# A change to a kernel

A Trainium2 kernel in raw Bass. Each change is traced through the code before it is run; then its result is given, and at the end why.

## The inputs

From the reference program:

~~~python
kernel_name = 'mk_flamingo_gated_d4_seqx_r8_0c566b'
~~~

The reference program's inputs, by name, type and shape:

~~~text
x: float32 [4, 512, 128]
ctx_1024: float32 [4, 32, 128]
mask_1x1xSxS2_ik0: int32 [1, 1, 512, 32]
g_xattn: float32 [4]
g_ffn: float32 [4]
L0_xattn_Wq: float32 [128, 128]
L0_xattn_bq: float32 [128]
L0_xattn_Aq: float32 [8, 128]
L0_xattn_Bq: float32 [128, 8]
L0_xattn_Wk: float32 [128, 128]
L0_xattn_bk: float32 [128]
L0_xattn_Ak: float32 [8, 128]
L0_xattn_Bk: float32 [128, 8]
L0_xattn_Wv: float32 [128, 128]
L0_xattn_bv: float32 [128]
L0_xattn_Av: float32 [8, 128]
L0_xattn_Bv: float32 [128, 8]
L0_xattn_Wo: float32 [128, 128]
L0_xattn_bo: float32 [128]
L0_xattn_Ao: float32 [8, 128]
L0_xattn_Bo: float32 [128, 8]
L0_ffn_gate_w: float32 [32, 128]
L0_ffn_gate_bias: float32 [32]
L0_ffn_expert_gate: float32 [32, 64, 128]
L0_ffn_expert_up: float32 [32, 64, 128]
L0_ffn_expert_down: float32 [32, 128, 64]
L0_ffn_shared_gate: float32 [128, 128]
L0_ffn_shared_up: float32 [128, 128]
L0_ffn_shared_down: float32 [128, 128]
L1_xattn_Wq: float32 [128, 128]
L1_xattn_bq: float32 [128]
L1_xattn_Wk: float32 [128, 128]
L1_xattn_bk: float32 [128]
L1_xattn_Wv: float32 [128, 128]
L1_xattn_bv: float32 [128]
L1_xattn_Wo: float32 [128, 128]
L1_xattn_bo: float32 [128]
L1_ffn_router_w: float32 [8, 128]
L1_ffn_w_fc: float32 [8, 128, 512]
L1_ffn_b_fc: float32 [8, 512]
L1_ffn_w_proj: float32 [8, 512, 128]
L1_ffn_b_proj: float32 [8, 128]
L2_xattn_weight: float32 [128, 128]
L2_xattn_kp_w: float32 [128, 128]
L2_xattn_kp_b: float32 [128]
L2_ffn_gate_w: bfloat16 [32, 128]
L2_ffn_bias: float32 [32]
L2_ffn_W1: bfloat16 [32, 128, 64]
L2_ffn_W3: bfloat16 [32, 128, 64]
L2_ffn_W2: bfloat16 [32, 64, 128]
L2_ffn_sw1: bfloat16 [64, 128]
L2_ffn_sw3: bfloat16 [64, 128]
L2_ffn_sw2: bfloat16 [128, 64]
L3_xattn_Wk: float32 [128, 128]
L3_xattn_Wv: float32 [128, 128]
L3_xattn_bv: float32 [128]
L3_xattn_Wq: float32 [128, 128]
L3_xattn_bq: float32 [128]
L3_xattn_Wo: float32 [128, 128]
L3_xattn_bo: float32 [128]
L3_ffn_router_w: float32 [128, 16]
L3_ffn_expert_bias: float32 [16]
L3_ffn_shared_w1: float32 [1, 128, 512]
L3_ffn_shared_w2: float32 [1, 128, 512]
L3_ffn_shared_w3: float32 [1, 512, 128]
L3_ffn_routed_w1: float32 [16, 128, 128]
L3_ffn_routed_w2: float32 [16, 128, 128]
L3_ffn_routed_w3: float32 [16, 128, 128]
~~~

## The kernel

This version passes the check below. Parts that the changes do not touch are left out, as marked.

~~~python
from contextlib import ExitStack
import concourse.bass as bass
import numpy as np
from concourse import mybir
F32 = mybir.dt.float32
F32R = mybir.dt.float32r
BF16 = mybir.dt.bfloat16
I32 = mybir.dt.int32
ALU = mybir.AluOpType
ACT = mybir.ActivationFunctionType
AX = mybir.AxisListType.X
B, S, D = 4, 512, 128
TB = S // 128
KEYS = 32
HEADS, DK = 16, 8
# ... lines 16 to 19 left out
N_EXP = [32, 8, 32, 16]
# ... lines 21 to 28 left out
C_ID, C_HEAD, C_TRI, C_SEL, C_SEL16, C_SEL8, C_DFT = 0, 128, 144, 272, 304, 320, 328
FWD_RE_E, FWD_IM_E, FWD_RE_O, FWD_IM_O, W_IM_E, W_RE_E2, INV_RE_E, INV_IM_E, INV_RE_O, INV_IM_O = 0, 2, 4, 6, 8, 9, 10, 12, 14, 16
N_DFT = 18
C_ALL = C_DFT + N_DFT * 128
# ... lines 33 to 61 left out
    def link(self, ins):
        self.n += 1
        ins.then_inc(self.sem, 1)
        self.eng.wait_ge(self.sem, self.n)
def build(nc, a, out, stages=8):
    with ExitStack() as ctx:
        def sb(name, shape, dt=F32):
            return ctx.enter_context(nc.sbuf_tensor(name, shape, dt))
        def sem(name):
            return ctx.enter_context(nc.semaphore(name))
        psum = ctx.enter_context(nc.psum_tensor("psum", [128, 8, 512], F32))
        bank = [psum[:, i, :] for i in range(8)]
        G, U, W, ACC, T = bank[0:2], bank[2:4], bank[4:6], bank[6], bank[7]
        const = sb("const", [128, C_ALL])
        ident = const[:, C_ID:C_ID + 128]
        headmask = const[:, C_HEAD:C_HEAD + HEADS]
# ... lines 78 to 81 left out
        ones_row = sb("ones_row", [1, 128])
# ... lines 83 to 87 left out
        xn = sb("xn", [128, B * TB, D])
        xt = sb("xt", [128, 2, S])
# ... lines 90 to 96 left out
        hb = sb("hb", [128, 4, 512])
# ... lines 98 to 100 left out
        wk = sb("wk", [128, 6, 512])
        g_all = sb("g_all", [128, 8])
        tg = sb("tg", [128, 8])
# ... lines 104 to 109 left out
        bcol = sb("bcol", [128, 9])
# ... lines 111 to 117 left out
        mask_add = sb("mask_add", [128, TB, KEYS], BF16)
        anykeep = sb("anykeep", [128, TB])
        stats = sb("stats", [128, TB, 6])
        mv = sb("mv", [128, TB, 2])
        veps = sb("veps", [128, TB])
        rstd = sb("rstd", [128, TB])
# ... lines 124 to 131 stand in the diff
        t8 = sb("t8", [128, TB, 8])
# ... lines 133 to 147 left out
        d_x = [sem(f"d_x{b}") for b in range(B)]
# ... lines 149 to 156 stand in the diff
        wk_flat = wk[:, :, :].rearrange("p a c -> p (a c)")
        KEYS0 = KEYS + S
        p0 = [wk_flat[:, 0:544], wk_flat[:, 544:1088]]
        pt0 = [wk_flat[:, 1088:1600], wk_flat[:, 1600:2112]]
# ... lines 161 to 166 stand in the diff
        ctx_nat = hb[:, 2, 0:128]
        kpw_nat = hb[:, 3, 0:128]
# ... lines 169 to 179 left out
        early = const[:, C_DFT:]
        v0c = early[0:KEYS, 0:512].rearrange("p (b d) -> p b d", b=B)
# ... lines 182 to 188 stand in the diff
            return t[:, :].rearrange("p (k c) -> p k c", k=4)
# ... lines 190 to 219 left out
        QN = {l: quads_nat(l) for l in (1, 2, 3)}
        QBASE = {1: NQ0, 2: NQ0 + len(QN[1]), 3: NQ0 + len(QN[1]) + len(QN[2])}
# ... lines 222 to 233 left out
        def quad(r):
# ... lines 235 to 238 left out
            layer = 1 if r < QBASE[2] else 2 if r < QBASE[3] else 3
# ... lines 240 to 245 stand in the diff
            return CB[l] + b * NC[l] + c
        def softmax_num(l, b):
            return b if l == 1 else 16 + b
# ... lines 249 to 254 stand in the diff
                return None
# ... lines 256 to 259 left out
        def _(sp):
# ... lines 261 to 267 stand in the diff
                sp.dma_start(x[:, TB * b:TB * b + TB, :], a["x"][b].rearrange("(k p) d -> p k d", p=128)).then_inc(d_x[b], 16)
            for r in range(NQ):
                if r == QBASE[2]:
                    sp.wait_ge(q["x_done"], min(12, 4 * stages))
# ... lines 272 to 274 left out
                dst = stage[:, r % 2, :]
# ... lines 276 to 280 left out
                if layer == 2:
                    dst = dst.bitcast(BF16)[:, 0:512]
                src = QL0[r][0] if layer == 0 else QN[layer][r - QBASE[layer]][0]
                if len(src.shape) == 3:
                    dst = dst.rearrange("p (c i) -> p c i", c=src.shape[1])
# ... lines 286 to 318 left out
        def _(pool):
# ... lines 320 to 336 left out
            def rsqrt(n):
                pool.wait_ge(q["veps_set"], n + 1)
                pool.tensor_tensor(rstd[:, :], veps[:, :], neghalf[:, :], ALU.pow).then_inc(q["rstd_set"], 1)
            def split_low(r):
# ... lines 341 to 343 left out
                    pool.sem_inc(q["stage_used"], 1)
                    return
                src = stage[:, r % 2, :].rearrange("p (c h) -> p c h", c=4)
                pool.tensor_tensor(wb_lo[:, slot:slot + 4, :], src, wb_hi[:, slot:slot + 4, :].bitcast(F32),
                                   ALU.subtract).then_inc(q["stage_used"], 1)
            def low(l, b, c):
                k = knum(l, b, c)
# ... lines 351 to 374 stand in the diff
                    pool.tensor_copy(wa_hi[:, 48:51, :], sw_t[:, :, :]).then_inc(q["shared2"], 1)
                for b in range(B):
                    for c in range(NC[l]):
# ... lines 378 to 383 stand in the diff
        @block.scalar
        def _(act):
            for dst, src in SMALL:
                act.dma_start(dst, src).then_inc(d_small, 16)
# ... lines 388 to 390 left out
            act.activation(rw_hi[:, :], rw[:, :], ACT.Copy).then_inc(q["prep_act"], 1)
            def weights0(r):
                act.wait_ge(q["l0w_ps"], r + 1)
                slot, n, _ = quad(r)
# ... lines 395 to 404 stand in the diff
                i = softmax_num(l, b)
# ... lines 406 to 427 stand in the diff
                act.activation(xt_hi[:, b % 2, :], T[:, :], ACT.Copy).then_inc(q["xhi_done"], 1)
            def pre_score(l, b):
                act.wait_ge(q["logits_ps"], fnum(l, b))
                E = N_EXP[l]
                src = T[:, 0:TB * E].rearrange("p (k e) -> p k e", k=TB)
                if l == 1:
                    act.wait_ge(q["rsm_sub"], b + 1)
                    act.activation(rt[:, :, 0:E], rt[:, :, 0:E], ACT.Exp).then_inc(q["score_done"], 1)
                else:
                    act.activation(rt[:, :, 0:E], src, ACT.Sigmoid).then_inc(q["score_done"], 1)
            def pre_comb(l, b):
                rows = 3 * N_EXP[l]
                act.wait_ge(q["combt_ps"], fnum(l, b))
                act.activation(comb_t[0:rows, b % 2, :], T[:, :].bitcast(BF16)[0:rows, 0:S], ACT.Copy).then_inc(q["combt_done"], 1)
            def unit(l, b, c):
# ... lines 443 to 446 left out
                if l == 1:
                    act.activation(hb[:, k % 4, :], bank[k % 4][:, :], ACT.Gelu_apprx_tanh,
                                   bias=bfc[:, c:c + 1]).then_inc(q["sg_done"], 1)
# ... lines 450 to 491 left out
            for s in range(stages):
                l = s // 2
                if s == 0:
# ... lines 495 to 498 left out
                    for i in range(16):
# ... lines 500 to 502 left out
                        if i < 12:
                            if i % 4 == 0:
                                xf(0, i // 4 + 1)
# ... lines 506 to 512 stand in the diff
                            softmax_exp(l, b)
                        if b >= 1:
                            prob_t(l, b - 1)
                        if b + 2 < B and b + 2 >= 2:
# ... lines 517 to 534 stand in the diff
                    for i in range(5):
                        act.wait_ge(q["w_ps"], i + 1)
                        act.activation(wk[:, i, :], bank[1 + i][:, :], ACT.Copy).then_inc(q["w_sb"], 1)
                    for i in range(2):
# ... lines 539 to 546 stand in the diff
                            unit(l, b, c)
# ... lines 548 to 553 left out
                            if b + 1 < B:
                                if c == XHI_AT:
                                    pre_x(l, b + 1)
                                if c == SCORE_AT:
# ... lines 558 to 563 stand in the diff
                    high(l, B - 1, NC[l] - 1)
                    out_t(l, B - 1)
        @block.tensor
        def _(pe):
            t_uses = [0]
# ... lines 569 to 572 left out
            def mm(o, l, r, start, stop):
                return pe.matmul(o, l, r, start=start, stop=stop, skip_group_check=True)
# ... lines 575 to 578 left out
            b0, b1, b2, b3, b4, b5 = [bank[i] for i in range(6)]
            for j, src in enumerate((wnat[:, 0, :], wnat[:, 1, :], ctx_nat, wnat[:, 3, :])):
                last = pe.transpose(b0[:, 128 * j:128 * j + 128], src, ident)
            last.then_inc(q["prep_ps"], 1)
# ... lines 583 to 590 stand in the diff
            last.then_inc(q["prep_ps"], 1)
            pe.transpose(b4[:, 0:32], rw_nat[0:32, 0, :], ident[0:32, 0:32])
# ... lines 593 to 625 left out
            for r in range(NQ0):
# ... lines 627 to 631 left out
                last.then_inc(q["l0w_ps"], 1)
            pe.wait_ge(q["l0w_lo"], NQ0)
            def xt_in(s, b):
# ... lines 635 to 641 stand in the diff
                n = KW[l]
# ... lines 643 to 660 left out
            def values(l, b):
# ... lines 662 to 664 left out
                if b >= 2:
                    pe.wait_ge(q["x_done"], 4 * (2 * l) + b - 1)
                v = v3
# ... lines 668 to 718 stand in the diff
                use_t()
                E, off = N_EXP[l], (0, 32, 40, 72)[l]
                for k in range(TB):
                    o = T[:, E * k:E * k + E]
                    hi, lo = (t[:, b % 2, 128 * k:128 * k + 128] for t in (xt_hi, xt_lo))
                    rh, rl = rw_hi[:, off:off + E], rw_lo[:, off:off + E]
                    mm(o, lo, rl, True, False)
                    mm(o, lo, rh, False, False)
                    mm(o, hi, rl, False, False)
                    last = mm(o, hi, rh, False, True)
                last.then_inc(q["logits_ps"], 1)
# ... lines 730 to 735 left out
            def comb_in(l, b):
                rows = 3 * N_EXP[l]
# ... lines 738 to 780 left out
            def down(l, b, c):
# ... lines 782 to 784 left out
# ... lines 785 to 790 stand in the diff
                pe.wait_ge(q["hlo_done"], k + 1)
                mm(ACC[:, :], wh[:, s, :], h_hi[:, k % 3, :], c == 0 and l != 1, False)
# ... lines 793 to 842 left out
            for s in range(stages):
                l = s // 2
                if s == 0:
# ... lines 846 to 849 left out
                    for i in range(16):
# ... lines 851 to 855 left out
                        if i < 12:
                            if i % 4 == 0:
                                xt_in(0, i // 4 + 1)
                            else:
# ... lines 860 to 868 stand in the diff
                            xt_in(s, b + 2)
                            xf_base[(s, b + 2)] = t_uses[0]
# ... lines 871 to 873 left out
                        if b >= 1:
# ... lines 875 to 889 stand in the diff
# ... lines 890 to 907 left out
                else:
                    def pre(b, part):
# ... lines 910 to 913 left out
                        elif part == 2 and l == 2:
# ... lines 915 to 921 stand in the diff
# ... lines 922 to 924 left out
                    for b in range(B):
                        for c in range(NC[l]):
# ... lines 927 to 932 left out
                            if b + 1 < B:
# ... lines 934 to 939 stand in the diff
# ... lines 940 to 944 left out
            dve.tensor_copy(w0t[:, 1, :], bank[0][:, 128:256]).then_inc(ps, 1)
            dve.tensor_copy(ctxt, bank[0][:, 256:384]).then_inc(ps, 1)
# ... lines 947 to 952 stand in the diff
            dve.tensor_copy(bfc[:, :], bank[4][:, 128:160]).then_inc(ps, 1)
            dve.tensor_copy(bcol[:, :], bank[4][:, 160:169]).then_inc(ps, 1)
# ... lines 955 to 961 left out
            dve.scalar_tensor_tensor(w0, cols4(bank[6]), 2.0, w0t, ALU.mult, ALU.add).then_inc(ps, 1)
# ... lines 963 to 968 stand in the diff
            dve.tensor_tensor(v0row, bank[7][0:1, 128:256], bo[:, 0, :], ALU.add).then_inc(ps, 1)
            dve.tensor_scalar(kt1[:, 0, :], bank[7][:, 256:384], bcol[:, 4:5], None, ALU.add).then_inc(ps, 1)
            dve.tensor_scalar(kt1[:, 1, :], bank[7][:, 384:512], bcol[:, 5:6], None, ALU.add).then_inc(ps, 1)
# ... lines 972 to 976 left out
            sc = D ** -0.5
# ... lines 978 to 999 left out
                dve.sem_inc(q["stage_used"], 1)
            def norm(s, b):
                moments(s, b)
                scale_rows(s, b)
            def moments(s, b):
                if 4 * s + b:
                    dve.wait_ge(q["ln_done"], 4 * s + b)
                if s == 0:
                    dve.wait_ge(d_x[b], 16)
                else:
                    dve.wait_ge(q["x_done"], 4 * (s - 1) + b + 1)
                for k in range(TB):
                    last = dve.bn_stats(stats[:, k, :], x[:, TB * b + k, :])
                link(last)
                for k in range(TB):
                    last = dve.bn_aggr(mv[:, k, :], stats[:, k, :])
                link(last)
# ... lines 1017 to 1053 stand in the diff
            def lo_x(l, b):
                dve.wait_ge(q["xhi_done"], fnum(l, b))
                dve.tensor_tensor(xt_lo[:, b % 2, :], T[:, :], xt_hi[:, b % 2, :].bitcast(F32), ALU.subtract).then_inc(q["xlo_done"], 1)
                dve.wait_ge(q["xlo_done"], fnum(l, b))
                dve.sem_inc(q["T_free"], 1)
# ... lines 1059 to 1070 left out
            def route_shift(l, b):
                if l == 1:
                    E = N_EXP[l]
                    s_ = rt[:, :, 0:E]
                    dve.wait_ge(q["logits_ps"], fnum(l, b))
                    src = T[:, 0:TB * E].rearrange("p (k e) -> p k e", k=TB)
                    link(dve.tensor_reduce(wsum[:, :], src, AX, ALU.max))
                    dve.tensor_tensor(s_, src, wsum[:, :].unsqueeze(2).broadcast_to([128, TB, E]), ALU.subtract).then_inc(q["rsm_sub"], 1)
            def route(l, b):
                for part in (route_scores, route_groups, route_top, route_weigh):
                    part(l, b)
            def route_scores(l, b):
                E = N_EXP[l]
                s_ = rt[:, :, 0:E]
                c_ = ch[:, :, 0:E]
                if fnum(l, b) > 1:
                    dve.wait_ge(q["comb_done"], fnum(l, b) - 1)
                if l == 1:
                    dve.wait_ge(q["score_done"], fnum(l, b))
                    dve.sem_inc(q["T_free"], 1)
                    link(dve.tensor_reduce(wsum[:, :], s_, AX, ALU.add))
                    link(dve.reciprocal(wrec[:, :], wsum[:, :]))
                    link(dve.tensor_tensor(c_, s_, wrec[:, :].unsqueeze(2).broadcast_to([128, TB, E]), ALU.mult))
                    s_ = c_
                else:
                    dve.wait_ge(q["score_done"], fnum(l, b))
                    dve.sem_inc(q["T_free"], 1)
                    off = {0: 0, 2: 32, 3: 64}[l]
                    link(dve.tensor_tensor(c_, s_, rb[:, off:off + E].unsqueeze(1).broadcast_to([128, TB, E]), ALU.add))
# ... lines 1100 to 1124 left out
            def route_top(l, b):
                top(ch, N_EXP[l], TOP_K[l], mr)
            def route_weigh(l, b):
                E = N_EXP[l]
# ... lines 1129 to 1150 left out
            def route_end(l, b):
                E = N_EXP[l]
                m_, w_ = selm[:, :, 0:E], wsel[:, :, 0:E]
                if l == 2:
                    dve.wait_ge(q["cum_ps"], b + 1)
                    cum = T[:, 0:128].rearrange("p (k e) -> p k e", k=TB)
                    link(dve.tensor_scalar(m_, cum, CAPACITY + 0.5, None, ALU.is_lt))
                    dve.sem_inc(q["T_free"], 1)
                    link(dve.tensor_tensor(w_, w_, m_, ALU.mult))
                for j in range(2):
                    link(dve.tensor_copy(chl[:, :, E * j:E * j + E], w_))
                    rest = w_ if j == 0 else chl[:, :, 2 * E:3 * E]
                    last = dve.tensor_tensor(rest, w_, chl[:, :, E * j:E * j + E], ALU.subtract)
                    if j == 0:
                        link(last)
                last.then_inc(q["comb_done"], 1)
            def combt_free(l, b):
                dve.wait_ge(q["combt_done"], fnum(l, b))
                dve.sem_inc(q["T_free"], 1)
# ... lines 1170 to 1175 left out
                    dve.tensor_tensor(h, h, W[(k // 4) % 2][:, :], ALU.mult).then_inc(q["h_done"], 1)
# ... lines 1177 to 1180 left out
                    dve.tensor_tensor(h, h, W[k % 2][:, :], ALU.mult).then_inc(q["h_done"], 1)
                else:
                    dve.tensor_tensor(h, h, U[k % 2][:, :], ALU.mult).then_inc(q["h_done"], 1)
# ... lines 1184 to 1187 left out
            def probs0_out(i):
# ... lines 1189 to 1191 left out
                dve.tensor_copy(pt0[i % 2], W[i % 2][:, :]).then_inc(q["z_pt"], 1)
            def update0(i):
# ... lines 1194 to 1201 stand in the diff
                    dve.wait_ge(q["z_up"], i + 1)
                    dve.sem_inc(q["x_done"], 1)
            dve.wait_ge(q["act"], 1)
            for s in range(stages):
                l = s // 2
                if s == 0:
# ... lines 1208 to 1210 left out
                    for i in range(16):
# ... lines 1212 to 1216 left out
                        if i % 4 == 2 and i < 8:
# ... lines 1218 to 1225 stand in the diff
                            norm(s, b + 2)
# ... lines 1227 to 1229 left out
                        if b >= 1:
                            dve.wait_ge(q["pv_ps"], softmax_num(l, b))
                            update(s, b - 1, W[(b - 1) % 2], tg[:, l:l + 1])
# ... lines 1233 to 1256 stand in the diff
                    dve.tensor_tensor(hv[:, 0], blk[:, :, 0, :], blk[:, :, 2, :], ALU.add)
                    dve.tensor_tensor(hv[:, 1], blk[:, :, 1, :], blk[:, :, 3, :], ALU.add)
                    dve.tensor_tensor(hv[:, 2], blk[:, :, 0, :], blk[:, :, 2, :], ALU.subtract)
                    dve.tensor_tensor(hv[:, 3], blk[:, :, 1, :], blk[:, :, 3, :], ALU.subtract).then_inc(q["fft_in"], 1)
# ... lines 1261 to 1281 left out
                    for k in range(4):
                        o = xt[:, k % 2, :].rearrange("p (b d) -> p b d", b=B)
# ... lines 1284 to 1294 stand in the diff
                            mult(l, b, c)
                            if c == ADD_AT and b >= 1:
                                dve.wait_ge(q["outt_ps"], fnum(l, b - 1))
                                update(s, b - 1, T, tg[:, 4 + l:5 + l])
                                dve.wait_ge(q["x_done"], 4 * s + b)
                                dve.sem_inc(q["T_free"], 1)
                            if b + 1 < B:
# ... lines 1302 to 1317 left out
                                if c == WEIGH_AT:
# ... lines 1319 to 1324 stand in the diff
                    dve.sem_inc(q["T_free"], 1)
# ... lines 1326 to 1351 left out
~~~

## The check

Each version is built for the chip and then run in the instruction-level simulator with its race detector on. The run must end, and the outputs must be finite and agree with the reference within bounds. A version can fail by a data race, a semaphore race, a deadlock, NaN or inf, wrong values, a read of memory that it has not written, or a refusal by the build. The simulator fills memory that was never written with NaN and refuses most reads of bytes that still belong to an earlier tile. The race detector takes semaphore waits and drains, with what follows from them, as order. Queue order serves between TensorE's matmuls and transposes, except in the row-tile case below; on another engine it does not order a compute instruction's write after an earlier compute instruction's read, whatever the distance. It also counts as data races, when nothing orders them, two engines on one PSUM bank and 32-partition quadrant, reads included; two matmuls from different row tiles of one tiling mode into one bank and quadrant; and two Pool instructions in which different Q7 cores both read or both write the same 16 partitions, the cores being counted from each operand's start partition. A wait on an engine's compute instruction covers its earlier compute instructions. Most reads of SBUF or PSUM bytes last written under another tensor's name are refused, padding included.

## Change 1, to the kernel above

~~~diff
--- before.py
+++ after.py
@@ -124,8 +124,9 @@
         mx = sb("mx", [128, 16])
         zsum = sb("zsum", [128, 16])
         bq0s = sb("bq0s", [128, 1])
+        bq1s = sb("bq1s", [128, 1])
         sm = sb("sm", [128, 16])
-        sm1 = sb("sm1", [128, 16])
+        sm1 = const[:, C_SEL:C_SEL + 32].rearrange("p (i h) -> p i h", i=2)
         rt = sb("rt", [128, TB, 32])
         ch = sb("ch", [128, TB, 38])
         mr = sb("mr", [128, TB, 38])
@@ -149,8 +150,8 @@
         d_stage = [sem(f"d_stage{i}") for i in range(2)]
         names = """pool_set sel_set prep_ps prep_sb prep_act veps_set rstd_set ln_done xt_ps xhi_done xlo_done
             xf_done logits_ps score_done cum_need cum_ps comb_done combt_ps combt_done T_free g_done u_done sg_done
-            h_done hhi_done hlo_done down_done outt_done outt_ps x_done dve act pool s_ps s_sub s_exp s_prob
-            p_ps p_sb pv_ps l0w_ps l0w_hi l0w_lo stage_used mexp_max kbd_done m1_ps m1_sb fft_in fft_ps w_ps w_sb
+            h_done hhi_done hlo_done down_done outt_done outt_ps x_done dve act pool s_ps s_sub s_exp s_prob s_rec
+            p_ps p_sb pv_ps l0w_ps l0w_hi l0w_lo stage_used mexp_max kbd_done q1_need vbd_done v1_ps q1_ps fft_in fft_ps w_ps w_sb
             prod_done whi_done shared2 z_proj z_s z_max z_exp z_tr z_pt z_pp z_pv z_up inv_ps o_sb dw_done dwt_ps dwt_sb bf_done sw_done rsm_sub rsm_exp""".split()
         q = {n: sem(n) for n in names}
         wnat = wk[:, 0:3, :].rearrange("p a (m d) -> p (a m) d", m=4)
@@ -161,6 +162,8 @@
         ptc0 = [wk_flat[0:KEYS, 2112:2240], wk_flat[0:KEYS, 2240:2368]]
         w0t = xt[:, 0, :].rearrange("p (m d) -> p m d", m=4)
         w1t = xt[:, 1, :].rearrange("p (m d) -> p m d", m=4)
+        kbd1, vbd1, q1t = hb[:, 0:2, :], xt[:, 1, :], hb[:, 2:4, :]
+        v1 = xn[:, 2 * TB:, :].rearrange("p (a k) d -> p a (k d)", a=2)
         w3t = wk[:, 5, 0:384].rearrange("p (m d) -> p m d", m=3)
         ctxt = hb[:, 0, 0:128]
         kv3 = hb[:, 1, 0:256].rearrange("p (m c) -> p m c", m=2)
@@ -182,7 +185,6 @@
         w0 = early[:, 1792:2304].rearrange("p (m d) -> p m d", m=4)
         ctx0 = early[:, 512:640]
         v0row = early[0:1, 640:768]
-        crow1 = early[0:1, 768:1280]
         wq1, wo1t = early[:, 1280:1408], early[:, 1408:1536]
         kt1 = early[:, 1536:1792].rearrange("p (m c) -> p m c", m=2)
         def cols4(t):
@@ -240,6 +242,8 @@
             return QN[layer][r - QBASE[layer]][1:] + (layer,)
         def tnum(s, b):
             return 4 * TRANSPOSED[s] + b + 1
+        def xn_rows(s, b):
+            return TB * (b if s == 4 else b % 2)
         def fnum(l, b):
             return 4 * l + b + 1
         def knum(l, b, c):
@@ -249,6 +253,7 @@
         KW = {3: KEYS}
         NORM_AT, OUT_AT, BACK_AT, ADD_AT, XN_AT, XHI_AT, XLO_AT, LOGITS_AT, SCORE_AT = 0, 1, 0, 2, 2, 4, 5, 4, 6
         ROUTE_AT, RUN_AT, WEIGH_AT, COMB_AT, COMBT_AT = 7, 10, 12, 11, 13
+        NORM2_AT, XN2_AT, NORM3_AT, XN3_AT = 4, 6, 9, 11
         AHEAD = 3
         def split_round(l, b, c):
             if l == 3 or c % 4 != 2 or c > 14:
@@ -261,7 +266,7 @@
             sp.dma_start(const[:, 0:C_DFT], a["consts"][:, 0:C_DFT]).then_inc(d_const, 16)
             sp.dma_start(ctx_nat, a["ctx_1024"].rearrange("b t d -> (b t) d")).then_inc(d_wnat, 16)
             for i, n in enumerate([f"L{l}_xattn_W{w}" for l in (0, 1, 3) for w in "qkvo"]):
-                dst = wq1[:, :] if n == "L1_xattn_Wq" else w0t[:, 2, :] if n == "L0_xattn_Wv" else wnat[:, i, :]
+                dst = w0t[:, 2, :] if n == "L0_xattn_Wv" else wnat[:, i, :]
                 sp.dma_start(dst, a[n]).then_inc(d_wnat, 16)
             sp.dma_start(kpw_nat, a["L2_xattn_kp_w"]).then_inc(d_wnat, 16)
             for b in range(B):
@@ -351,24 +356,47 @@
                 pool.wait_ge(q["hhi_done"], k + 1)
                 pool.tensor_tensor(h_lo[:, k % 3, :], hb[:, k % 4, :], h_hi[:, k % 3, :].bitcast(F32),
                                    ALU.subtract).then_inc(q["hlo_done"], 1)
+            def by_heads(dst, j, b):
+                src = kt1[:, j, KEYS * b:KEYS * b + KEYS].unsqueeze(1).broadcast_to([128, HEADS, KEYS])
+                hm = headmask.unsqueeze(2).broadcast_to([128, HEADS, KEYS])
+                return pool.tensor_tensor(dst.rearrange("p (h t) -> p h t", h=HEADS), src, hm, ALU.mult)
             def kbd(b):
+                if b >= 2:
+                    pool.wait_ge(q["s_ps"], 4 * (b - 1))
+                by_heads(kbd1[:, b % 2, :], 0, b).then_inc(q["kbd_done"], 1)
+            def vbd(b):
                 if b >= 1:
-                    pool.wait_ge(q["m1_ps"], 3 * b)
-                for j in range(2):
-                    src = kt1[:, j, KEYS * b:KEYS * b + KEYS].unsqueeze(1).broadcast_to([128, HEADS, KEYS])
-                    hm = headmask.unsqueeze(2).broadcast_to([128, HEADS, KEYS])
-                    pool.tensor_tensor(hb[:, j, :].rearrange("p (h t) -> p h t", h=HEADS), src, hm,
-                                       ALU.mult).then_inc(q["kbd_done"], 1)
+                    pool.wait_ge(q["v1_ps"], b)
+                by_heads(vbd1, 1, b).then_inc(q["vbd_done"], 1)
+            def prob1(i):
+                pool.wait_ge(q["s_rec"], i + 1)
+                p = wk[:, i % 4, :].rearrange("p (h t) -> p h t", h=HEADS)
+                pool.tensor_tensor(p, p, sm1[:, i % 2, :].unsqueeze(2).broadcast_to([128, HEADS, KEYS]),
+                                   ALU.mult).then_inc(q["s_prob"], 1)
             for s in range(stages):
                 l = s // 2
+                if s == 2:
+                    pool.wait_ge(q["x_done"], 8)
+                    kbd(0)
+                    vbd(0)
+                    for i in range(16):
+                        b, k = divmod(i, TB)
+                        if k == 1 and b + 2 < B:
+                            rsqrt(4 * s + b + 2)
+                        prob1(i)
+                        if k == 0 and b + 1 < B:
+                            kbd(b + 1)
+                        if k == 2 and b + 1 < B:
+                            vbd(b + 1)
+                        if i == 11:
+                            rsqrt(4 * s + 4)
+                    continue
                 if s % 2 == 0:
-                    for b in range(B):
+                    for b in range(0 if s == 0 else 3 if s == 4 else 2, B):
                         rsqrt(4 * s + b)
-                    if s == 2:
-                        for b in range(B):
-                            kbd(b)
                     continue
-                rsqrt(4 * s)
+                if s != 3:
+                    rsqrt(4 * s)
                 if s == 3:
                     pool.wait_ge(q["x_done"], 8)
                     pool.wait_ge(q["prep_sb"], 9)
@@ -378,6 +406,10 @@
                         low(l, b, c)
                         if b + 1 < B and c == NORM_AT:
                             rsqrt(4 * s + b + 1)
+                        if b + 1 == B and s + 1 < stages:
+                            for j, at in enumerate((NORM_AT, NORM2_AT, NORM3_AT)):
+                                if c == at and (j < 2 or s == 3):
+                                    rsqrt(4 * s + 4 + j)
                         r = split_round(l, b, c)
                         if r is not None:
                             split_low(r)
@@ -395,10 +427,10 @@
                 act.activation(wa_hi[:, slot:slot + n, :], cols4(W[r % 2])[:, 0:n, :], ACT.Copy).then_inc(q["l0w_hi"], 1)
             def xf(s, b):
                 act.wait_ge(q["xt_ps"], tnum(s, b))
-                act.activation(xt[:, b % 2, :], T[:, :], ACT.Copy).then_inc(q["T_free"], 1)
+                act.activation(xt[:, 0 if s == 2 else b % 2, :], T[:, :], ACT.Copy).then_inc(q["T_free"], 1)
             def softmax_exp(l, b):
                 i = softmax_num(l, b)
-                n = KW[l] * TB if l in KW else 512
+                n = KW[l] * TB
                 act.wait_ge(q["s_sub"], i + 1)
                 act.activation(wk[:, 2 + b % 2, 0:n], wk[:, b % 2, 0:n], ACT.Exp).then_inc(q["s_exp"], 1)
             def prob_t(l, b):
@@ -406,22 +438,25 @@
                 act.wait_ge(q["p_ps"], i + 1)
                 if i >= 2:
                     act.wait_ge(q["pv_ps"], i - 1)
-                rows = KW[l] if l in KW else 128
-                src = U[b % 2] if l in KW else W[b % 2]
-                act.activation(wk[0:rows, 4 + b % 2, :], src[0:rows, :], ACT.Copy).then_inc(q["p_sb"], 1)
-            def m1(b):
-                sc = DK ** -0.5
-                act.wait_ge(q["m1_ps"], 3 * b + 1)
-                if b >= 1:
-                    act.wait_ge(q["s_ps"], 4 * b)
-                act.activation(hb[:, 2, :], T[:, :], ACT.Copy, scale=sc).then_inc(q["m1_sb"], 1)
-                act.wait_ge(q["m1_ps"], 3 * b + 2)
-                act.activation(crow1[:, :], T[0:1, :], ACT.Copy, scale=sc).then_inc(q["m1_sb"], 1)
-            def v1(b):
-                act.wait_ge(q["m1_ps"], 3 * b + 3)
-                if b >= 1:
-                    act.wait_ge(q["pv_ps"], 4 * b)
-                act.activation(hb[:, 3, :], T[:, :], ACT.Copy).then_inc(q["m1_sb"], 1)
+                act.activation(wk[0:KEYS, 4 + b % 2, :], U[b % 2][0:KEYS, :], ACT.Copy).then_inc(q["p_sb"], 1)
+            def exp1(i):
+                act.wait_ge(q["s_sub"], i + 1)
+                act.activation(wk[:, i % 4, :], wk[:, i % 4, :], ACT.Exp).then_inc(q["s_exp"], 1)
+            def prob_t1(i):
+                act.wait_ge(q["p_ps"], i + 1)
+                if i >= 2:
+                    act.wait_ge(q["pv_ps"], i - 1)
+                act.activation(wk[:, 4 + i % 2, :], W[i % 2][:, :], ACT.Copy).then_inc(q["p_sb"], 1)
+            def query1(b):
+                act.wait_ge(q["q1_ps"], b + 1)
+                if b >= 2:
+                    act.wait_ge(q["s_ps"], 4 * (b - 1))
+                act.activation(q1t[:, b % 2, :], T[:, :], ACT.Identity, bias=bq1s[:, 0:1], scale=DK ** -0.5).then_inc(q["T_free"], 1)
+            def value1(b):
+                act.wait_ge(q["v1_ps"], b + 1)
+                if b >= 2:
+                    act.wait_ge(q["pv_ps"], 4 * (b - 1))
+                act.activation(v1[:, b % 2, :], T[:, :], ACT.Copy).then_inc(q["T_free"], 1)
             def pre_x(l, b):
                 s = 2 * l + 1
                 act.wait_ge(q["xt_ps"], tnum(s, b))
@@ -506,7 +541,6 @@
                             else:
                                 project_out(i // 4 + 1, i % 4 - 1)
                 elif s % 2 == 0 and l in KW:
-                    xf(s, 0)
                     xf(s, 1)
                     for b in range(B + 1):
                         if b < B:
@@ -517,18 +551,26 @@
                             act.wait_ge(q["s_ps"], softmax_num(l, b) + 1)
                             xf(s, b + 2)
                 elif s == 2:
-                    for i in range(4 * B + 2):
-                        if i % 4 == 0 and i < 16:
-                            m1(i // 4)
-                            if i >= 8:
-                                act.wait_ge(q["s_ps"], i - 4)
-                            xf(s, i // 4)
-                        if i < 16:
-                            softmax_exp(1, i)
-                        if 1 <= i <= 16:
-                            prob_t(1, i - 1)
-                        if i % 4 == 0 and i < 16:
-                            v1(i // 4)
+                    query1(0)
+                    value1(0)
+                    exp1(0)
+                    for i in range(16):
+                        b, k = divmod(i, TB)
+                        if i + 1 < 16:
+                            exp1(i + 1)
+                        prob_t1(i)
+                        if b + 1 < B:
+                            if k == 0:
+                                xf(s, b + 1)
+                            if k == 1:
+                                query1(b + 1)
+                            if k == 3:
+                                value1(b + 1)
+                        if stages > 3:
+                            if i == 12:
+                                pre_x(1, 0)
+                            if i == 14:
+                                pre_score(1, 0)
                 elif s == 4:
                     act.wait_ge(q["dwt_ps"], 1)
                     act.activation(xt[:, 1, :], bank[0][:, :], ACT.Copy).then_inc(q["dwt_sb"], 1)
@@ -539,8 +581,9 @@
                         act.wait_ge(q["inv_ps"], i + 1)
                         act.activation(xt[:, i, :], bank[6 + i][:, :], ACT.Copy, scale=tg[:, 2:3]).then_inc(q["o_sb"], 1)
                 else:
-                    pre_x(l, 0)
-                    pre_score(l, 0)
+                    if l != 1:
+                        pre_x(l, 0)
+                        pre_score(l, 0)
                     pre_comb(l, 0)
                     for b in range(B):
                         for c in range(NC[l]):
@@ -558,6 +601,8 @@
                                     pre_score(l, b + 1)
                                 if c == COMBT_AT:
                                     pre_comb(l, b + 1)
+                            elif s in (1, 5) and s + 1 < stages and c == XHI_AT:
+                                xf(s + 1, 0)
                             r = split_round(l, b, c)
                             if r is not None:
                                 split_high(r)
@@ -583,8 +628,8 @@
             for j, src in enumerate((wnat[:, 5, :], wnat[:, 6, :], wnat[:, 7, :], kpw_nat)):
                 last = pe.transpose(b1[:, 128 * j:128 * j + 128], src, ident)
             last.then_inc(q["prep_ps"], 1)
-            for j in range(3):
-                last = pe.transpose(b2[:, 128 * j:128 * j + 128], wnat[:, 9 + j, :], ident)
+            for j, m in enumerate((9, 10, 11, 4)):
+                last = pe.transpose(b2[:, 128 * j:128 * j + 128], wnat[:, m, :], ident)
             last.then_inc(q["prep_ps"], 1)
             for j in range(4):
                 last = pe.transpose(b3[0:R, 128 * j:128 * j + 128], lora_b[:, j, :], ident)
@@ -635,7 +680,7 @@
                 pe.wait_ge(q["ln_done"], 4 * s + b + 1)
                 use_t()
                 for k in range(TB):
-                    last = pe.transpose(T[:, 128 * k:128 * k + 128], xn[:, TB * b + k, :], ident)
+                    last = pe.transpose(T[:, 128 * k:128 * k + 128], xn[:, xn_rows(s, b) + k, :], ident)
                 last.then_inc(q["xt_ps"], 1)
             xf_base = {}
             def scores(l, b):
@@ -668,51 +713,47 @@
                 for k in range(TB):
                     last = mm(W[b % 2][:, 128 * k:128 * k + 128], wk[0:n, 4 + b % 2, 128 * k:128 * k + 128], v[:, b, :], True, True)
                 last.then_inc(q["pv_ps"], 1)
-            def m1(b):
-                pe.wait_ge(q["kbd_done"], 2 * b + 2)
+            def query1(b):
                 use_t()
-                mm(T[:, :], wq1[:, :], hb[:, 0, :], True, True).then_inc(q["m1_ps"], 1)
-                pe.wait_ge(q["m1_sb"], 3 * b + 1)
-                mm(T[0:1, :], bcol[:, 3:4], hb[:, 0, :], True, True).then_inc(q["m1_ps"], 1)
-                pe.wait_ge(q["m1_sb"], 3 * b + 2)
-                t_uses[0] -= 1
-            def v1(b):
+                mm(T[:, :], wq1[:, :], xt[:, 0, :], True, True).then_inc(q["q1_ps"], 1)
+                q1_base[b] = t_uses[0]
+            def value1(b):
+                pe.wait_ge(q["vbd_done"], b + 1)
                 use_t()
                 for j in range(4):
-                    last = mm(T[:, 128 * j:128 * j + 128], hb[:, 1, 128 * j:128 * j + 128], wo1t[:, :], True, True)
-                last.then_inc(q["m1_ps"], 1)
-                pe.wait_ge(q["m1_sb"], 3 * b + 3)
-                t_uses[0] -= 1
+                    last = mm(T[:, 128 * j:128 * j + 128], vbd1[:, 128 * j:128 * j + 128], wo1t[:, :], True, True)
+                last.then_inc(q["v1_ps"], 1)
+                v1_base[b] = t_uses[0]
+            q1_base, v1_base = {}, {}
             def scores1(i):
                 b, k = divmod(i, TB)
                 if k == 0:
-                    m1(b)
-                    xt_in(2, b)
-                    xf_base[(2, b)] = t_uses[0]
-                    pe.wait_ge(q["T_free"], xf_base[(2, b)])
+                    pe.wait_ge(q["T_free"], q1_base[b])
+                    pe.wait_ge(q["kbd_done"], b + 1)
                 o = bank[i % 4]
                 if i >= 4:
                     pe.wait_ge(q["s_sub"], i - 3)
-                mm(o[:, :], ones_row[:, :], crow1[:, :], True, False)
                 mm(o[:, :].rearrange("p (h t) -> p h t", h=HEADS), ident_bf[:, :],
-                   mask_add[:, k, :].unsqueeze(1).broadcast_to([128, HEADS, KEYS]), False, False)
-                mm(o[:, :], xt[:, b % 2, 128 * k:128 * k + 128], hb[:, 2, :], False, True).then_inc(q["s_ps"], 1)
+                   mask_add[:, k, :].unsqueeze(1).broadcast_to([128, HEADS, KEYS]), True, False)
+                mm(o[:, :], q1t[:, b % 2, 128 * k:128 * k + 128], kbd1[:, b % 2, :], False, True).then_inc(q["s_ps"], 1)
             def probs_t1(i):
                 pe.wait_ge(q["s_prob"], i + 1)
                 if i >= 2:
                     pe.wait_ge(q["p_sb"], i - 1)
                 for j in range(4):
-                    last = pe.transpose(W[i % 2][:, 128 * j:128 * j + 128], wk[:, 2 + i % 2, 128 * j:128 * j + 128], ident)
+                    last = pe.transpose(W[i % 2][:, 128 * j:128 * j + 128], wk[:, i % 4, 128 * j:128 * j + 128], ident)
                 last.then_inc(q["p_ps"], 1)
             def values1(i):
                 b, k = divmod(i, TB)
                 pe.wait_ge(q["p_sb"], i + 1)
+                if k == 0:
+                    pe.wait_ge(q["T_free"], v1_base[b])
                 if k == 0 and b >= 1:
                     pe.wait_ge(q["x_done"], 8 + b)
                 o = ACC[:, 128 * k:128 * k + 128]
                 mm(o, ones_row[:, :], bo[:, 1, :], True, False)
                 for j in range(4):
-                    last = mm(o, wk[:, 4 + i % 2, 128 * j:128 * j + 128], hb[:, 3, 128 * j:128 * j + 128], False, j == 3)
+                    last = mm(o, wk[:, 4 + i % 2, 128 * j:128 * j + 128], v1[:, b % 2, 128 * j:128 * j + 128], False, j == 3)
                 last.then_inc(q["pv_ps"], 1)
             def logits(l, b):
                 pe.wait_ge(q["xlo_done"], fnum(l, b))
@@ -785,6 +826,8 @@
                 if c == 0:
                     if fnum(l, b) > 4 * l + 1:
                         pe.wait_ge(q["outt_done"], fnum(l, b) - 1)
+                    else:
+                        pe.wait_ge(q["x_done"], 8 * l + 4)
                     if l == 1:
                         for j in range(3):
                             mm(ACC[:, :], bproj_bf[:, j, :], comb_t[0:24, b % 2, :], j == 0, False)
@@ -860,9 +903,8 @@
                                 project(i // 4 + 1, i % 4 - 1)
                     values0(15)
                 elif s % 2 == 0 and l in KW:
-                    for b in range(2):
-                        xt_in(s, b)
-                        xf_base[(s, b)] = t_uses[0]
+                    xt_in(s, 1)
+                    xf_base[(s, 1)] = t_uses[0]
                     scores(l, 0)
                     for b in range(B):
                         if b + 2 < B:
@@ -875,15 +917,29 @@
                             values(l, b - 1)
                     values(l, B - 1)
                 elif s == 2:
+                    query1(0)
+                    value1(0)
                     scores1(0)
+                    scores1(1)
                     for i in range(16):
-                        if i + 1 < 16:
-                            scores1(i + 1)
+                        b, k = divmod(i, TB)
+                        if i + 2 < 16:
+                            scores1(i + 2)
                         probs_t1(i)
                         if i >= 1:
                             values1(i - 1)
-                        if i % 4 == 0:
-                            v1(i // 4)
+                        if b + 1 < B:
+                            if k == 0:
+                                xt_in(2, b + 1)
+                            if k == 1:
+                                query1(b + 1)
+                            if k == 3:
+                                value1(b + 1)
+                        if stages > 3:
+                            if i == 12:
+                                xt_in(3, 0)
+                            if i == 13:
+                                logits(1, 0)
                     values1(15)
                 elif s == 4:
                     pe.wait_ge(q["dw_done"], 1)
@@ -915,7 +971,7 @@
                             running(b)
                         elif part == 3:
                             comb_in(l, b)
-                    for p in range(4):
+                    for p in range(3 if l == 1 else 0, 4):
                         pre(0, p)
                     pe.wait_ge(q["stage_used"], NQ if l == 3 else QBASE[l + 1])
                     if l == 2:
@@ -934,6 +990,9 @@
                                 for at, p in ((XN_AT, 0), (LOGITS_AT, 1), (RUN_AT, 2), (COMB_AT, 3)):
                                     if c == at:
                                         pre(b + 1, p)
+                            elif s in (1, 5) and s + 1 < stages and c == XN_AT:
+                                xt_in(s + 1, 0)
+                                xf_base[(s + 1, 0)] = t_uses[0]
                     out_back(l, B - 1)
         @block.vector
         def _(dve):
@@ -947,6 +1006,7 @@
             dve.wait_ge(q["prep_ps"], 4)
             dve.tensor_copy(w1t, cols4(bank[1])).then_inc(ps, 1)
             dve.tensor_copy(lora_bt[:, :, :], cols4(bank[3])[0:R]).then_inc(ps, 1)
+            dve.tensor_copy(wq1[:, :], bank[2][:, 384:512])
             dve.tensor_copy(w3t, cols4(bank[2])[:, 0:3, :]).then_inc(ps, 1)
             dve.wait_ge(q["prep_ps"], 6)
             dve.tensor_copy(rw[:, 0:72], bank[4][:, 0:72]).then_inc(ps, 1)
@@ -963,6 +1023,7 @@
             dve.wait_ge(ps, 10)
             dve.tensor_copy(wo1t[:, :], w1t[:, 2, :])
             dve.tensor_copy(ctx0, ctxt).then_inc(ps, 1)
+            dve.tensor_scalar(bq1s[:, :], bcol[:, 3:4], DK ** -0.5, None, ALU.mult)
             dve.tensor_scalar(bq0s[:, :], bcol[:, 0:1], D ** -0.5, None, ALU.mult).then_inc(ps, 1)
             dve.wait_ge(q["prep_ps"], 8)
             dve.tensor_copy(w0[:, 2, :], bank[7][:, 0:128]).then_inc(ps, 1)
@@ -1017,37 +1078,49 @@
                 dve.tensor_scalar(veps[:, :], mv[:, :, 1], EPS, None, ALU.add).then_inc(q["veps_set"], 1)
             def scale_rows(s, b):
                 dve.wait_ge(q["rstd_set"], 4 * s + b + 1)
+                before = (s, b - 2) if s != 4 and b >= 2 else (s - 1, b + 2) if b < 2 else None
+                if before and before[0] >= 0 and before[0] != 4:
+                    dve.wait_ge(q["xt_ps"], tnum(*before))
                 for k in range(TB):
-                    last = dve.tensor_scalar(xn[:, TB * b + k, :], x[:, TB * b + k, :], mv[:, k, 0:1], rstd[:, k:k + 1],
+                    last = dve.tensor_scalar(xn[:, xn_rows(s, b) + k, :], x[:, TB * b + k, :], mv[:, k, 0:1], rstd[:, k:k + 1],
                                              ALU.subtract, ALU.mult)
                 last.then_inc(q["ln_done"], 1)
             def shift(l, b):
                 i = softmax_num(l, b)
-                if l in KW:
-                    g, n, src = TB, KW[l], G[b % 2]
-                else:
-                    g, n, src = HEADS, KEYS, bank[b % 4]
+                dve.wait_ge(q["s_ps"], i + 1)
+                dve.wait_ge(q["s_sub"], i)
+                if b >= 2:
+                    dve.wait_ge(q["s_exp"], i - 1)
+                src = G[b % 2][:, 0:TB * KEYS].rearrange("p (g n) -> p g n", g=TB)
+                link(dve.tensor_reduce(mx[:, 0:TB], src, AX, ALU.max))
+                dve.tensor_tensor(wk[:, b % 2, 0:TB * KEYS].rearrange("p (g n) -> p g n", g=TB), src,
+                                  mx[:, 0:TB].unsqueeze(2).broadcast_to([128, TB, KEYS]), ALU.subtract).then_inc(q["s_sub"], 1)
+            def normalise(l, b):
+                i = softmax_num(l, b)
+                p = wk[:, 2 + b % 2, 0:TB * KEYS].rearrange("p (g n) -> p g n", g=TB)
+                dve.wait_ge(q["s_exp"], i + 1)
+                dve.wait_ge(q["s_prob"], i)
+                link(dve.tensor_reduce(sm[:, 0:TB], p, AX, ALU.add))
+                link(dve.reciprocal(sm1[:, 0, 0:TB], sm[:, 0:TB]))
+                dve.tensor_tensor(p, p, sm1[:, 0, 0:TB].unsqueeze(2).broadcast_to([128, TB, KEYS]), ALU.mult).then_inc(q["s_prob"], 1)
+            def shift1(i):
                 dve.wait_ge(q["s_ps"], i + 1)
                 if i >= 1:
                     dve.wait_ge(q["s_sub"], i)
+                if i >= 4:
+                    dve.wait_ge(q["p_ps"], i - 3)
+                src = bank[i % 4][:, :].rearrange("p (h t) -> p h t", h=HEADS)
+                link(dve.tensor_reduce(mx[:, :], src, AX, ALU.max))
+                dve.tensor_tensor(wk[:, i % 4, :].rearrange("p (h t) -> p h t", h=HEADS), src,
+                                  mx[:, :].unsqueeze(2).broadcast_to([128, HEADS, KEYS]), ALU.subtract).then_inc(q["s_sub"], 1)
+            def sums1(i):
+                dve.wait_ge(q["s_exp"], i + 1)
+                link(dve.tensor_reduce(sm[:, :], wk[:, i % 4, :].rearrange("p (h t) -> p h t", h=HEADS), AX, ALU.add))
+                link(dve.reciprocal(sm[:, :], sm[:, :]))
                 if i >= 2:
-                    dve.wait_ge(q["s_exp"], i - 1)
-                src = src[:, 0:g * n].rearrange("p (g n) -> p g n", g=g)
-                link(dve.tensor_reduce(mx[:, 0:g], src, AX, ALU.max))
-                dve.tensor_tensor(wk[:, b % 2, 0:g * n].rearrange("p (g n) -> p g n", g=g), src,
-                                  mx[:, 0:g].unsqueeze(2).broadcast_to([128, g, n]), ALU.subtract).then_inc(q["s_sub"], 1)
-            def normalise(l, b):
-                i = softmax_num(l, b)
-                g, n = (TB, KW[l]) if l in KW else (HEADS, KEYS)
-                p = wk[:, 2 + b % 2, 0:g * n].rearrange("p (g n) -> p g n", g=g)
-                dve.wait_ge(q["s_exp"], i + 1)
-                if i >= 1:
-                    dve.wait_ge(q["s_prob"], i)
-                link(dve.tensor_reduce(sm[:, 0:g], p, AX, ALU.add))
-                link(dve.reciprocal(sm1[:, 0:g], sm[:, 0:g]))
-                if l == 1:
-                    link(dve.tensor_scalar(sm1[:, :], sm1[:, :], anykeep[:, b % TB:b % TB + 1], None, ALU.mult))
-                dve.tensor_tensor(p, p, sm1[:, 0:g].unsqueeze(2).broadcast_to([128, g, n]), ALU.mult).then_inc(q["s_prob"], 1)
+                    dve.wait_ge(q["s_prob"], i - 1)
+                dve.tensor_scalar(sm1[:, i % 2, :], sm[:, :], anykeep[:, i % TB:i % TB + 1], None, ALU.mult).then_inc(q["s_rec"], 1)
+                dve.wait_ge(q["s_rec"], i + 1)
             def update(s, b, src, scale):
                 dve.scalar_tensor_tensor(x[:, TB * b:TB * b + TB, :], cols4(src), scale, x[:, TB * b:TB * b + TB, :],
                                          ALU.mult, ALU.add).then_inc(q["x_done"], 1)
@@ -1194,8 +1267,8 @@
                 dve.wait_ge(q["z_pv"], i + 1)
                 if i:
                     dve.wait_ge(q["z_up"], i)
-                link(dve.reciprocal(sm1[:, 0:1], zsum[:, i:i + 1]))
-                link(dve.tensor_scalar(sm[:, 0:1], sm1[:, 0:1], tg[:, 0:1], None, ALU.mult))
+                link(dve.reciprocal(sm1[:, 0, 0:1], zsum[:, i:i + 1]))
+                link(dve.tensor_scalar(sm[:, 0:1], sm1[:, 0, 0:1], tg[:, 0:1], None, ALU.mult))
                 dve.scalar_tensor_tensor(x[:, i, :], ACC[:, 0:128], sm[:, 0:1], x[:, i, :],
                                          ALU.mult, ALU.add).then_inc(q["z_up"], 1)
                 if i % TB == TB - 1:
@@ -1218,8 +1291,6 @@
                             norm(0, i // 4 + 2)
                     update0(15)
                 elif s % 2 == 0 and l in KW:
-                    norm(s, 0)
-                    norm(s, 1)
                     shift(l, 0)
                     for b in range(B):
                         if b + 2 < B:
@@ -1233,24 +1304,40 @@
                     dve.wait_ge(q["pv_ps"], softmax_num(l, B - 1) + 1)
                     update(s, B - 1, W[(B - 1) % 2], tg[:, l:l + 1])
                 elif s == 2:
-                    for b in range(B):
-                        norm(s, b)
-                    shift(1, 0)
+                    shift1(0)
                     for i in range(16):
+                        b, k = divmod(i, TB)
                         if i + 1 < 16:
-                            shift(1, i + 1)
-                        normalise(1, i)
-                        if i % 4 == 1 and i > 4:
-                            dve.wait_ge(q["pv_ps"], i - 1)
-                            update(s, i // 4 - 1, ACC, tg[:, 1:2])
+                            shift1(i + 1)
+                        if k == 1 and b >= 1:
+                            dve.wait_ge(q["pv_ps"], 4 * b)
+                            update(s, b - 1, ACC, tg[:, 1:2])
+                        if k == 1 and b + 2 < B:
+                            moments(s, b + 2)
+                        if k == 2 and b + 2 < B:
+                            scale_rows(s, b + 2)
+                        if stages > 3 and i == 13:
+                            lo_x(1, 0)
+                        sums1(i)
+                        if stages > 3:
+                            if i == 10:
+                                moments(3, 0)
+                            if i == 11:
+                                scale_rows(3, 0)
+                            if i == 14:
+                                route_shift(1, 0)
+                                route_scores(1, 0)
+                            if i == 15:
+                                route_top(1, 0)
+                                route_weigh(1, 0)
+                                route_end(1, 0)
                     dve.wait_ge(q["pv_ps"], 16)
                     update(s, 3, ACC, tg[:, 1:2])
                 elif s == 4:
                     for b in range(B):
                         dve.tensor_scalar(xt[:, 0, 128 * b:128 * b + 128], w2conv[:, :], kmod[:, b:b + 1], None, ALU.mult) if b < B - 1 else \
                             dve.tensor_scalar(xt[:, 0, 128 * b:128 * b + 128], w2conv[:, :], kmod[:, b:b + 1], None, ALU.mult).then_inc(q["dw_done"], 1)
-                    for b in range(B):
-                        norm(s, b)
+                    norm(s, 3)
                     dve.wait_ge(q["ln_done"], 4 * s + B)
                     blk = xn[:, :, :].rearrange("p (b k) d -> p b k d", b=B)
                     hv = hb[:, :, :].rearrange("p m (b d) -> p m b d", b=B)
@@ -1284,11 +1371,11 @@
                         dve.tensor_tensor(xv[:, :, k, :], xv[:, :, k, :], o, ALU.add if k < 2 else ALU.subtract).then_inc(q["x_done"], 1)
                     dve.wait_ge(q["x_done"], 20)
                 else:
-                    norm(s, 0)
-                    lo_x(l, 0)
-                    route_shift(l, 0)
-                    route(l, 0)
-                    route_end(l, 0)
+                    if l != 1:
+                        norm(s, 0)
+                        lo_x(l, 0)
+                        route(l, 0)
+                        route_end(l, 0)
                     combt_free(l, 0)
                     for b in range(B):
                         for c in range(NC[l]):
@@ -1319,6 +1406,13 @@
                                     route_end(l, b + 1)
                                 if c == COMBT_AT:
                                     combt_free(l, b + 1)
+                            elif s + 1 < stages:
+                                for j, (at, xn_at) in enumerate(((NORM_AT, XN_AT), (NORM2_AT, XN2_AT), (NORM3_AT, XN3_AT))):
+                                    if j < 2 or s == 3:
+                                        if c == at:
+                                            moments(s + 1, j)
+                                        if c == xn_at:
+                                            scale_rows(s + 1, j)
                     dve.wait_ge(q["outt_ps"], fnum(l, B - 1))
                     update(s, B - 1, T, tg[:, 4 + l:5 + l])
                     dve.wait_ge(q["x_done"], 4 * s + B)
~~~

### Trace

1. The diff, in order.
- Tensors: `bq1s` is new. `sm1` moves from its own tensor to `const[:, 272:304]`, viewed [128,2,16].
- Semaphores: `s_rec`, `q1_need`, `vbd_done`, `v1_ps`, `q1_ps` are added; `m1_ps`, `m1_sb` are dropped.
- Views: `kbd1` = hb 0-1, `q1t` = hb 2-3, `vbd1` = xt 1, `v1` = xn rows 8-15. `crow1` is gone.
- Helpers: `xn_rows` gives rows 0-7 except at s=4; `NORM2_AT` to `XN3_AT` are added.
- SP: Wq of layer 1 goes to `wnat` slot 4.
- Pool: `by_heads`, `kbd`, `vbd`, `prob1`, a stage 2 loop, moved `rsqrt` calls.
- ACT: `exp1`, `prob_t1`, `query1`, `value1`; `xf` uses slot 0 in stage 2; early `xf` in stages 1 and 5; router work of stage 3 in stage 2.
- PE: a fourth transpose in bank 2, `query1`, `value1`, scores two ahead, a new wait in `down`, early `xt_in`.
- DVE: `wq1` copy, `bq1s`, a `xt_ps` wait in `scale_rows`, split softmax, moved norms.

2. Weight algebra. The old `mm(T, wq1, kbd)` contracted over the projected axis, so natural Wq had that axis on partitions. The new `mm(T, wq1, xt[:, 0, :])` contracts over D and needs the transpose. Enumeration index 4 is L1 Wq, bank 2 columns 384:512 hold its transpose, and DVE copies it after `prep_ps` 4, which includes bank 2's increment. The following `w3t` copy carries an increment that covers the copy. The bias becomes `bcol[:, 3:4] * DK**-0.5` with the same scale on T: (xW+b)·sc, equal to the removed `crow1` term. `bq1s` reads `bcol` after `ps` 10, next to the `bq0s` read. Scores now start with the mask matmul, `True, False`, which clears the bank's bits; one accumulation follows. The values agree.

3. Can `sm1` destroy a constant still needed? `update0` first writes const column 272 in stage 0. The readers of the C_SEL columns are in left-out lines; `sel_set` suggests a Pool setup copy, but that cannot be read off. No printed line reads those columns later. A residual risk remains. Space shrinks.

4. `v1` against xn. Stages 0-3 now use rows 0-7: `TB * (b % 2)`. `value1` writes rows 8-15 in stage 2. Their next writer is `scale_rows(4,2)`, whose `before` is None. DVE has already passed `pv_ps` 16 at the end of stage 2, so all v1 reads are over. Slot reuse: `value1(2)` waits `pv_ps` 4, the last value read of b=0. Closed.

5. Reuse of rows 0-7. (2,2) waits `tnum(2,0)`; (2,3) waits `tnum(2,1)`; (3,0) waits `tnum(2,2)`, issued at PE i=4 while the write is at i=11. (4,0) waits (3,2), and (4,1) waits (3,3). (5,0) skips its wait since stage 4 does not transpose; the stage 4 reads are DVE's own and those of PE's matmuls. Does queue order alone stand there? `fft_in` leads through the matmuls to `x_done` 20, on which DVE waits, so the reads are ordered. Closed.

6. rsqrt numbering. Pool issues 0-3, 4-7, then 8 and 9 in stage 1; 10 at i=1, 11 at i=5, 12 at i=11; stage 3 gives 13-15 and 16,17,18; stage 4 gives 19; stage 5 gives 20-23 and 24,25; stage 6 gives 26,27; stage 7 the rest. DVE's moments run in the same order. At i=11 Pool takes `prob1(11)` first, which needs `sums1(11)`; DVE does `sums1(11)` before `scale_rows(3,0)`. No cycle. `moments(4,2)` needs `x_done` 15, given by the c=2 update of b=3, and stands at c=9.

7. Bank T in stage 2. PE uses: q0, v0, x1 (i=0), q1 (1), v1 (3), x2, q2, v2, x3, q3, v3 (11), xt(3,0) (12), logits (13). ACT frees the first eleven in the same order; DVE frees the last two in `lo_x` and `route_scores`. `use_t` is left out; its established counter serialises uses, so increments from ACT and DVE alternate only through a PE use. The single `xt[:, 0]` is safe: `xf(2,1)` follows `xt_ps` of a transpose behind query1(0), and query1(1) follows the `T_free` of that copy.

8. The score operands. q1t slot b%2 is rewritten for b=2 after `s_ps` 4, when the four scores of b=0 are done; `kbd(2)` has the same wait. Scores(4) is issued at i=2 after `T_free >= q1_base[1]` and `kbd_done` 2. `vbd(1)` waits `v1_ps` 1. At entry, Pool waits `x_done` 8, while ACT writes hb slot 2 after `q1_ps`; PE reached query1 after its last `hlo_done` waits, which cover Pool's reads of hb. PE writes banks 0 and 1 after the final T_free of stage 1, which DVE gives after its multiplications. Closed.

9. Softmax buffers. wk slot i%4: `shift1(4)` waits `p_ps` 1, the transposes of i=0. ACT exponentiates in place after `s_sub`; DVE sums after `s_exp`; Pool multiplies in place after `s_rec`, which covers the DVE read. The `sm1` slot of i=2 is written after `s_prob` 1, the read by `prob1(0)`. `sm` is read and then `s_rec` is waited before the next reduce. At i=15 every wait has the same distance. Bank i%4 is rewritten after `s_sub` i-3. Pool operands all start at partition 0, so cores stay on their own partitions. PSUM is not touched by Pool. Stage 6 has DVE increment `s_prob` to 17 only after waiting for 16.

10. Deadlock near the end of stage 2. PE i=12 does probs_t1(12), values1(11), xt_in(3,0). DVE i=13 does update(2,2) with `pv_ps` 12, then `lo_x`, needing ACT's `pre_x` at i=12, after `prob_t1(12)`; that needs `p_ps` 13, which came from sums1(12). PE i=13 values1(12) needs `x_done` 11 from that update, and probs_t1(13) needs sums1(13), after `lo_x`; `lo_x` needs nothing from PE i=13. At i=14 DVE does sums1(14) first, then `route_shift` on `logits_ps` 5; ACT's `pre_score` follows `prob_t1(14)`, fed by sums1(14). DVE's `score_done` wait is met. No cycle. A middle trip, i=5: update waits `pv_ps` 4 from PE i=4, and precedes sums1(5). Fine.

11. Dropped stage starts. `down` now waits `x_done` 8l+4 at b=0: 4, 12, 20, 28, each the last update of stage 2l, so ACC is free. For l=1, banks 0-3 are free because `s_prob` 16 implies `s_sub` 16; W follows `p_sb` 16. hb is rewritten only after unit matmuls behind the last scores. The const reload for the DFT waits `x_done` 12, after kt1, wq1 and wo1t reads. Stage 6's `xt[:, 0]` is filled in stage 5, after stage 4's reads reached `x_done` 20.

12. Weighing. No printed chain is broken. The riskiest new access visible is ACT's `v1` in xn rows 8-15 against the early norm of stage 4; it is closed by `dve.wait_ge(q["pv_ps"], 16)`. The unseen readers of C_SEL behind `sm1` are the main doubt. A pass is the forecast.

Verdict before the run: it passes the check (chance of passing: 80 in 100).

### Result

The version passed the check.

## Why change 1 passed

A near version failed with a data race:

~~~text
PsumBankConflict: PSUM bank conflict (core 0): PE WRITE(psum) and the earlier DVE READ(psum) both use PSUM bank 6, partitions 0-31, and nothing orders them: the earlier instruction is DVE instruction #722 and engine PE is only synchronized with DVE instructions through #721.
[cut]
~~~

From that version to this one:

~~~diff
--- before.py
+++ after.py
@@ -827,4 +827,6 @@
                     if fnum(l, b) > 4 * l + 1:
                         pe.wait_ge(q["outt_done"], fnum(l, b) - 1)
+                    else:
+                        pe.wait_ge(q["x_done"], 8 * l + 4)
                     if l == 1:
                         for j in range(3):
~~~

The weak place is the first write of ACC (bank 6) in stage 3. `update(s, 3, ACC, tg[:, 1:2])` reads ACC at the end of stage 2. Before the change, `norm(s, 0)` of stage 3 followed that update on DVE, so the PE wait on `ln_done` in `xt_in` covered it. Now `scale_rows(3, 0)` runs at i = 11, and `route_end(1, 0)`, with its `comb_done`, at i = 15. Both come before the update, so neither orders it.

In `down`, the three `mm(ACC[:, :], bproj_bf[:, j, :], ...)` for l = 1 stand before `pe.wait_ge(q["hlo_done"], k + 1)`. The chain through `h_done` would come after the update, but too late for them. `pe.wait_ge(q["x_done"], 8 * l + 4)` waits for 12, the twelfth update, and closes this.

The near version lacks exactly that `else` branch. Its message reports a PE write and a DVE read on bank 6, with PE synchronized only through DVE #721 while the read is #722. That read is likely this update and the write likely the first bproj matmul. The deciding rule is in the PSUM page of the Trainium skill and in the check: two engines may not be on one bank and quadrant unordered.

On a chip. No chip run of this version is shown, and a pass in the simulator leaves that open.

The trace in hindsight. The forecast was right. Step 11 decided it: `down` waits for 4, 12, 20, 28, and for l = 1 the value 12 is the last update of stage 2. It did not say why the wait is needed: the bproj matmuls precede the `hlo_done` wait, and the early norm took away the old cover. Step 12 ranked `v1` as the riskiest access; the near run shows that ACC was a real one. Step 3 (readers of the C_SEL columns), step 5 (the path from `fft_in` to `x_done`), step 7 (`use_t`) and step 11 (the const reload) rested on left-out lines. The pass settles the C_SEL doubt of step 3 for the simulator only.

To carry over. When a norm or router step moves ahead of the previous stage's last update, check what else its semaphore ordered, in particular the first PE write to the PSUM bank which that update reads, including matmuls issued before the next wait.
